# A change to a kernel

A Trainium2 kernel in raw Bass. Each change is traced through the code before it is run; then its result is given, and at the end why.

## The inputs

From the reference program:

~~~python
kernel_name = 'mk_seq_postln_d1_jaxref_r8_e421c1'
~~~

The reference program's inputs, by name, type and shape:

~~~text
L0_attn_x: float32 [4, 256, 512]
L0_attn_wq: float32 [512, 512]
L0_attn_wk: float32 [512, 512]
L0_attn_wv: float32 [512, 512]
L0_attn_wo: float32 [512, 512]
L0_ffn_w_gate: float32 [1376, 512]
L0_ffn_w_up: float32 [1376, 512]
L0_ffn_w_down: float32 [512, 1376]
~~~

## The kernel

This version passes the check below. Parts that the changes do not touch are left out, as marked.

~~~python
import concourse.bass as bass
from concourse import mybir
from contextlib import ExitStack
F32 = mybir.dt.float32
F32R = mybir.dt.float32r
BF16 = mybir.dt.bfloat16
ALU = mybir.AluOpType
ACT = mybir.ActivationFunctionType
P = 128
B, T, C, H, D = 4, 256, 512, 32, 16
INTER = 1376
NI = -(-INTER // P)
NT = T // P
NTT = B * NT
NC = C // P
SW = 3 * P
BIG = 1.0e30
HUGE = 3.0e38
SLOT = 8 * D
SROWS = 6 * D
QPAIR = 2
OCT = 8
PAIRS = H // QPAIR
OCTS = H // OCT
# ... lines 25 to 30 stand in the diff
PIECE1, PIECE2 = 2, 5
QUARTER = 0.25
TO_HALVES = 2.0 ** 23 - 512
# ... lines 34 to 36 left out
HALF = 512
NHALF = B * T // HALF
K_ID = 0
# ... lines 40 to 75 stand in the diff
    with ctx:
        def sb(name, shape, dt, where=ctx):
            return where.enter_context(nc.sbuf_tensor(name, shape, dt))
        K = sb("K", [P, NK], F32)
        ident = K[:, K_ID:K_ID + P]
        Y03 = sb("Y03", [P, 4 * C], F32)
        XH, XR, XL = [None] * 2, [None] * 2, [None] * 2
# ... lines 83 to 92 left out
        ph1 = ctx.enter_context(ExitStack())
        WQH = sb("WQH", [P, 3, NC, C], F32R, ph1)
        WQL = sb("WQL", [P, 3, NC, C], F32R, ph1)
# ... lines 96 to 99 left out
        T1 = sb("T1", [P, 2, C], F32, ph1)
        RQ = sb("RQ", [P, 4, C], F32, ph1)
        QS = sb("QS", [P, 2, NT, H // 2 * P], BF16, ph1)
        QT = [sb(f"QT{o}", [P, 2, OCT, T], BF16, ph1) for o in range(OCTS)]
# ... lines 104 to 124 stand in the diff
        with ExitStack() as ph3:
            d_sb = sb("d_sb", [P, 2, C], F32, ph3)
            d_c = sb("d_c", [P, 2, C], F32, ph3)
            d_a = sb("d_a", [P, 2, C], F32, ph3)
# ... lines 129 to 147 left out
        IQ = sb("IQ", [P, NI * B * T], F32R)
        DH = sb("DH", [P, NI, C], F32R)
        DL = sb("DL", [P, NI, C], F32R)
        bank = [ctx.enter_context(nc.psum_tensor(f"bank{i}", [P, 512], F32)) for i in range(4)]
# ... lines 152 to 162 stand in the diff
        S = {n: ctx.enter_context(nc.semaphore("s_" + n)) for n in names}
        block = ctx.enter_context(nc.Block())
        def wait(eng, name, value):
            if not (isinstance(value, int) and value <= 0):
                eng.wait_ge(S[name], value)
# ... lines 168 to 173 stand in the diff
        @block.sync
        def _(sp):
            def load_xt(b):
                wait(sp, "proj", (b - 1) * 4)
                wait(sp, "vals", (b - 1) * NT)
                sp.dma_start(XR[b % 2][:, :, :], xT[b].rearrange("(c p) t -> p c t", p=P)).then_inc(S[f"xt_in{b % 2}"], 16)
            def load_xn(b):
                wait(sp, "y_out", b * NT)
                sp.dma_start(RES[:, :, :], x[b].rearrange("(t p) c -> p t c", p=P)).then_inc(S["xn_in"], 16)
            def stacks(k):
                b, o = divmod(k, OCTS)
                wait(sp, "stt", OCT * (k - OCTS) + OCT)
                for a in range(2):
                    for t in range(NT):
                        sp.wait_ge(S["lo"], b * 8 + (o // 2) * 4 + a * NT + t + 1)
                        sp.dma_start_transpose(QT[o][:, a, :, t * P:(t + 1) * P],
                                               QS[:, a, t, (o % 2) * OCT * P:(o % 2 + 1) * OCT * P]).then_inc(S[f"stk{o}"], 16)
            def load_gu(i, slot):
                sp.wait_ge(S["vals"], NT * B)
                wait(sp, "gu_lo", i - 1)
                sp.dma_start(gu_raw[:, slot, :], wgu[bass.ds(i, 1)].rearrange("o p n -> p (o n)")).then_inc(S[f"gu_in{slot}"], 16)
            def load_wd(i, slot):
                wait(sp, "wd_lo", i - 1)
# ... lines 197 to 238 left out
                sp.wait_ge(S["z_out"], t + 1)
                sp.dma_start(out[t * P:(t + 1) * P, :], o[:, t % 2, :]).then_inc(S[f"stored{t % 2}"], 16)
            for r in range(2):
# ... lines 242 to 251 stand in the diff
            def split_wd(i, slot):
                pool.wait_ge(S["wd_hi"], i + 1)
                at = bass.ds(i, 1)
                nc.gpsimd.tensor_tensor(DL[:, at, :].rearrange("p o n -> p (o n)"), wd_raw[:, slot, :],
                                        DH[:, at, :].rearrange("p o n -> p (o n)").bitcast(F32), ALU.subtract).then_inc(S["wd_lo"], 1)
            def x_lo(n):
                pool.wait_ge(S["xh"], n)
                nc.gpsimd.tensor_tensor(XL[n % 2][:, :, :], XR[n % 2][:, :, :], XH[n % 2][:, :, :].bitcast(F32), ALU.subtract).then_inc(S["xl"], 1)
            def rest(n, half, m):
                pool.wait_ge(S["hi"], n * 8 + half * 4 + m + 1)
                nc.gpsimd.tensor_tensor(rotated(m, half), rotated(m, half), slots(n, m, half, slice(PIECE1, PIECE1 + 1)), ALU.subtract).then_inc(S["rest"], 1)
# ... lines 263 to 268 stand in the diff
                b, s = divmod(g, PAIRS)
                if b < B:
                    for m in {1: [0], 2: [1], 3: [2], 4: [3]}.get(s, []):
                        rest(b, 1, m)
# ... lines 273 to 278 stand in the diff
                    rstd(b - 2, s // 2)
                if g in GU_STEPS:
                    i = GU_STEPS.index(g)
# ... lines 282 to 297 left out
            for t in range(NTT):
                pool.wait_ge(S["z_var"], t + 1)
                nc.gpsimd.tensor_tensor(mz[:, t % 2, 3:4], mz[:, t % 2, 2:3], K[:, K_HALF:K_HALF + 1], ALU.pow).then_inc(S["z_rstd"], 1)
        @block.scalar
        def _(act):
            def w_hi(u):
                w, c, n = UNITS[u]
                act.wait_ge(S[f"w_in{u}"], 16)
                nc.scalar.activation(WQH[:, w, c:c + n, :] if w < 3 else WOH[:, c:c + n, :], w_raw[:, w, c:c + n, :], ACT.Copy).then_inc(S["w_hi"], 1)
            def x_hi_first(c):
                act.wait_ge(S[f"x_in{c}"], 16)
                nc.scalar.activation(XH[0][:, c, :], XR[0][:, c, :], ACT.Copy).then_inc(S["xh0"], 1)
            def x_hi(n):
                act.wait_ge(S[f"xt_in{n % 2}"], (n + 1) // 2 * 16)
                wait(act, "proj", (n - 1) * 4)
                wait(act, "vals", (n - 1) * NT)
                nc.scalar.activation(XH[n % 2][:, :, :], XR[n % 2][:, :, :], ACT.Copy).then_inc(S["xh"], 1)
            def sine(n, m, at):
                a, t = divmod(m, NT)
                act.wait_ge(S["proj"], n * 4 + m + 1)
                wait(act, "rope", n * 4 + m - 1)
                sin = K[:, K_ROT + 4 * t + 2 * a + 1:K_ROT + 4 * t + 2 * a + 2]
                nc.scalar.activation(T1[:, m % 2, :], bank[at][:, :], ACT.Copy, scale=sin).then_inc(S["t1"], 1)
# ... lines 321 to 328 stand in the diff
                    wait(act, f"stk{i}" if half else f"stk{2 + i}", 64 * (n + half))
                at = (Q_AT, K_AT)[m // NT][0]
                nc.scalar.activation(slots(n, m, half, at), rotated(m, half).broadcast_to((P, H // 2, 3, D)), ACT.Copy).then_inc(S["hi"], 1)
            def second_piece(n, half, m):
                act.wait_ge(S["rest"], n * 8 + half * 4 + m + 1)
                at = (Q_AT, K_AT)[m // NT][1]
                nc.scalar.activation(slots(n, m, half, at), rotated(m, half).broadcast_to((P, H // 2, 2, D)), ACT.Copy).then_inc(S["mid"], 1)
# ... lines 336 to 342 stand in the diff
            def exps(p):
                wait(act, "pv", (2 * p - R_PTS) // 4 + 1)
# ... lines 345 to 359 stand in the diff
                nc.scalar.activation(YH[half][:, :, r * P:(r + 1) * P], bank[at][:, :].rearrange("p (c t) -> p c t", c=NC), ACT.Copy).then_inc(S["yh"], 1)
            def evacuate(item):
                kind, n, b, at = item[:4]
                if kind == "proj" and n < 4:
# ... lines 364 to 368 left out
                elif kind == "gate":
                    act.wait_ge(S["g_mm"], n + 1)
                    act.wait_ge(S["lo"], 8 * B)
                    nc.scalar.activation(f_sil[:, n, :], bank[at][:, :], ACT.Copy).then_inc(S["gu_out"], 1)
                elif kind == "up":
                    act.wait_ge(S["u_mm"], n + 1)
                    for i in range(OCTS):
                        act.wait_ge(S[f"stk{i}"], 64 * B)
                    nc.scalar.activation(f_v[:, n, :], bank[at][:, :], ACT.Copy).then_inc(S["gu_out"], 1)
            def split_gu(i, raw, slot, used):
                act.wait_ge(S[f"gu_in{raw}"], (i - raw) * 8 + 16)
                wait(act, "u_mm", used)
                nc.scalar.activation(GH[:, slot, :], gu_raw[:, raw, :], ACT.Copy).then_inc(S["gu_hi"], 1)
# ... lines 382 to 416 left out
            for g in range(STEPS):
                b, s = divmod(g, PAIRS)
                if LAG_M <= g <= NP + 1 and (g - LAG_M) % 4 == 0:
# ... lines 420 to 427 stand in the diff
                        if m:
                            second_piece(b, 1, m - 1)
                    if s == 4:
                        second_piece(b, 1, 3)
                if b + 1 < B:
                    for m in {9: [0], 10: [1], 11: [2], 12: [3]}.get(s, []):
                        first_piece(b + 1, 0, m)
                        if m:
                            second_piece(b + 1, 0, m - 1)
                    if s == 12:
# ... lines 438 to 446 stand in the diff
                    i = GU_STEPS.index(g)
                    split_gu(i, i % 2, i, 0)
            def silu(n, slot):
                src = f_sil[:, slot, :] if isinstance(n, int) and n < EARLY else bG[slot][:, :]
                act.wait_ge(S["g_mm"], n + 1)
                if isinstance(n, int) and n < EARLY:
                    act.wait_ge(S["gu_out"], 2 * n + 1)
                elif isinstance(n, int) and n < 4:
                    act.wait_ge(S["uv"], n - 1)
                nc.scalar.activation(f_sil[:, slot, :], src, ACT.Silu, scale=1.0 / 128).then_inc(S["sil"], 1)
            def magnitude_and_sign(n):
                act.wait_ge(S["f_clip"], n + 1)
                nc.scalar.activation(f_a[:, :], f_c[:, :], ACT.Abs).then_inc(S["f_abs"], 1)
# ... lines 460 to 466 stand in the diff
            for item in DENSE[-2:]:
                evacuate(item)
            magnitude_and_sign(1)
# ... lines 470 to 504 left out
        def _(dve):
            def w_lo(u):
# ... lines 507 to 509 left out
                hi, lo = (WQH[:, w, c, :], WQL[:, w, c, :]) if w < 3 else (WOH[:, c, :], WOL[:, c, :])
                nc.vector.tensor_tensor(lo, w_raw[:, w, c, :], hi.bitcast(F32), ALU.subtract).then_inc(S["w_lo"], 1)
            def rotate(n, m, at):
                a, t = divmod(m, NT)
                dve.wait_ge(S["t1"], n * 4 + m + 1)
                wait(dve, "lo", (n - 1) * 8 + 4 + m + 1)
                cos = K[:, K_ROT + 4 * t + 2 * a:K_ROT + 4 * t + 2 * a + 1]
                src = bank[at][:, :].rearrange("p (h e d) -> p h e d", e=2, d=D // 2)
                sn = T1[:, m % 2, :].rearrange("p (h e d) -> p h e d", e=2, d=D // 2)
                dst = RQ[:, m, :].rearrange("p (h e d) -> p h e d", e=2, d=D // 2)
                nc.vector.scalar_tensor_tensor(out=dst[:, :, 0, :], in0=src[:, :, 0, :], scalar=cos, in1=sn[:, :, 1, :],
                                               op0=ALU.mult, op1=ALU.subtract)
                nc.vector.scalar_tensor_tensor(out=dst[:, :, 1, :], in0=src[:, :, 1, :], scalar=cos, in1=sn[:, :, 0, :],
                                               op0=ALU.mult, op1=ALU.add).then_inc(S["rope"], 1)
            def third_piece(n, half, m):
                dve.wait_ge(S["mid"], n * 8 + half * 4 + m + 1)
                at = (Q_AT, K_AT)[m // NT][2]
                nc.vector.tensor_tensor(slots(n, m, half, at), rotated(m, half), slots(n, m, half, slice(PIECE2, PIECE2 + 1)), ALU.subtract).then_inc(S["lo"], 1)
            def maximum(p):
                g, u = divmod(2 * p, OCT)
                if u == 0:
                    wait(dve, "mp", g - 1)
                for half in range(2):
                    dve.wait_ge(S["sc"], 2 * p + half + 1)
                    for t, cols in ((0, slice(0, P)), (1, slice(P, SW))):
                        above = K[:, K_MASK + P:K_MASK + 2 * P] if t == 0 else K[:, K_MASK:K_MASK + 2 * P]
                        last = nc.vector.tensor_tensor_reduce(out=SM[:, half, cols], in0=s_pair[:, half, cols], in1=above, scale=1.0, scalar=HUGE,
                                                              op0=ALU.add, op1=ALU.min, accum_out=nb[:, g % 2, t, u + half:u + half + 1])
# ... lines 538 to 563 stand in the diff
                nc.vector.tensor_tensor(RES[:, t, :], bank[at][:, :], RES[:, t, :], ALU.add).then_inc(S["res"], 1)
                dve.wait_ge(S["res"], n * NT + t + 1)
                nc.vector.bn_stats(st[:, t, :], RES[:, t, :]).then_inc(S["ln_dve"], 1)
# ... lines 567 to 569 left out
                nc.vector.tensor_scalar(mv[:, t, 2:3], mv[:, t, 1:2], EPS, None, ALU.add).then_inc(S["ln_var"], 1)
            def layernorm(n, t):
                dve.wait_ge(S["ln_rstd"], n * NT + t + 1)
                nc.vector.tensor_scalar(y_tile(n * NT + t), RES[:, t, :], mv[:, t, 0:1], mv[:, t, 3:4],
                                        ALU.subtract, ALU.mult).then_inc(S["y_out"], 1)
            def y_lo(t, at):
                half, r = divmod(t, NTT // NHALF)
                dve.wait_ge(S["yh"], t + 1)
                nc.vector.tensor_tensor(YL[half][:, :, r * P:(r + 1) * P], bank[at][:, :].rearrange("p (c t) -> p c t", c=NC),
                                        YH[half][:, :, r * P:(r + 1) * P].bitcast(F32), ALU.subtract).then_inc(S["yl"], 1)
            def use(item):
# ... lines 581 to 590 stand in the diff
                    y_lo(n, at)
            strips = QS[:, :, :, :].rearrange("p a t (h k) -> p (a t) h k", k=P)
            nc.vector.memset(strips[:, :, :, SROWS:P], 0.0).then_inc(S["pads"], 1)
            dve.wait_ge(S["pads"], 1)
            own = QS[:, 1, :, :].rearrange("p t (o h k) -> p t o h k", h=OCT, k=P)
# ... lines 596 to 601 stand in the diff
                w_lo(c)
            w_lo(4)
# ... lines 604 to 610 left out
            nc.vector.tensor_tensor(XL[1][:, :, :], XR[1][:, :, :], XH[1][:, :, :].bitcast(F32), ALU.subtract).then_inc(S["xl1"], 1)
# ... lines 612 to 618 left out
            for g in range(STEPS):
# ... lines 620 to 627 left out
                if b + 1 < B:
                    for m in {11: [0], 12: [1], 13: [2, 3]}.get(s, []):
# ... lines 630 to 637 stand in the diff
                early = isinstance(n, int) and n < EARLY
                dve.wait_ge(S["sil"], n + 1)
                dve.wait_ge(S["gu_out" if early else "u_mm"], 2 * n + 2 if early else n + 1)
                nc.vector.tensor_tensor(f_v[:, v, :], f_sil[:, slot, :], f_v[:, v, :] if early else bU[slot][:, :], ALU.mult).then_inc(S["uv"], 1)
            def whole(src, halves, wholes, sem, count):
                nc.vector.tensor_scalar(halves, src, -QUARTER, TO_HALVES, ALU.add, ALU.add).then_inc(S[sem], 1)
                dve.wait_ge(S[sem], count + 1)
                nc.vector.tensor_scalar(wholes, halves, TO_WHOLES, FROM_WHOLES, ALU.add, ALU.add).then_inc(S[sem], 1)
                dve.wait_ge(S[sem], count + 2)
            def truncate(n, at, v):
                dve.wait_ge(S["uv"], n + 1)
                nc.vector.tensor_scalar(f_c[:, :], f_v[:, v, :], -128.0, 127.0, ALU.max, ALU.min).then_inc(S["f_clip"], 1)
                dve.wait_ge(S["f_abs"], n + 1)
# ... lines 651 to 667 stand in the diff
            silu_up(3, 1, 3)
            truncate(2, 2 * B * T, 2)
            truncate(3, 3 * B * T, 3)
# ... lines 671 to 684 left out
            def second_layernorm(t):
# ... lines 686 to 689 left out
                nc.vector.tensor_scalar(o[:, r, :], z[:, r, :], mz[:, r, 0:1], mz[:, r, 3:4], ALU.subtract, ALU.mult).then_inc(S["z_out"], 1)
            for t in range(NTT):
# ... lines 692 to 698 left out
                nc.vector.tensor_tensor(z[:, r, :], d_n[:, r, 1, :], d_s[:, r, :], ALU.mult).then_inc(S["o_dve"], 1)
                dve.wait_ge(S["o_dve"], t * 4 + 1)
                nc.vector.tensor_tensor(z[:, r, :], z[:, r, :], y_tile(t), ALU.add).then_inc(S["o_dve"], 1)
# ... lines 702 to 706 left out
                nc.vector.tensor_scalar(mz[:, r, 2:3], mz[:, r, 1:2], EPS, None, ALU.add).then_inc(S["z_var"], 1)
            second_layernorm(NTT - 1)
        @block.tensor
        def _(pe):
            def product(dst, c, ah, al, bh, bl):
                nc.tensor.matmul(dst, ah, bh, start=(c == 0), stop=False)
                nc.tensor.matmul(dst, ah, bl, start=False, stop=False)
                return nc.tensor.matmul(dst, al, bh, start=False, stop=(c == NC - 1))
# ... lines 715 to 730 stand in the diff
            def strips(dst, slot, k, which):
                for c in which:
                    last = weights_by_y(dst, slot, k, c, 0)
                return last
            def dense(item, c):
                what, n, m, at = item[:4]
                dst = bank[at]
                if c == 0:
                    bank_free(item)
                if what == "proj":
                    w, t = divmod(n, NT)
                    if m == 0:
                        pe.wait_ge(S["xl0"], c + 1)
                    elif c == 0 and m == 1:
                        pe.wait_ge(S["xl1"], 1)
                    elif c == 0:
                        pe.wait_ge(S["xl"], m - 1)
                    pe.wait_ge(S["w_lo"], c + 1 if w == 0 else NC + 2 * (w - 1) + c // 2 + 1)
                    tok = slice(t * P, (t + 1) * P)
                    last = product(dst[:, :], c, XH[m % 2][:, c, tok], XL[m % 2][:, c, tok], WQH[:, w, c, :], WQL[:, w, c, :])
                    done = "proj" if w < 2 else "vals"
# ... lines 752 to 758 stand in the diff
                elif what in ("gate", "up"):
                    if c == 0:
                        pe.wait_ge(S["gu_lo"], n + 1)
                        pe.wait_ge(S["yl"], NTT // 2)
                    last = weights_by_y(dst, n, what == "up", c, 0)
                    done = "g_mm" if what == "gate" else "u_mm"
                else:
                    pe.wait_ge(S["y_out"], n + 1)
                    for i in range(NC):
                        last = nc.tensor.transpose(dst[:, i * P:(i + 1) * P], y_tile(n)[:, i * P:(i + 1) * P], ident)
# ... lines 769 to 799 stand in the diff
                o = j // 4
                if j % 4 == 0:
                    pe.wait_ge(S[f"stk{o}"], 64 * (b + 1))
                for half in range(2):
                    wait(pe, "mx", 2 * p + half - 1)
                    q = QT[o][0:SROWS, 0, (2 * j + half) % OCT, :]
                    k = QT[o][0:SROWS, 1, (2 * j + half) % OCT, :]
                    to = s_pair[:, half, :]
                    nc.tensor.matmul(to[:, 0:P], q[:, 0:P], k[:, 0:P], start=True, stop=True)
                    nc.tensor.matmul(to[:, P:SW], q[:, P:T], k[:, 0:T], start=True, stop=True).then_inc(S["sc"], 1)
            def shifted(p):
# ... lines 811 to 814 left out
                for half in range(2):
                    wait(pe, "pr", 2 * p + half - 1)
                    q = QT[g % OCTS][0:MROWS, 0, (2 * j + half) % OCT, :]
                    k = QT[g % OCTS][0:MROWS, 1, (2 * j + half) % OCT, :]
                    to = st_pair[:, half, :]
                    nc.tensor.matmul(to[:, 0:T], maskb[:, 0, :], identb[:, :, :], start=True, stop=False)
                    nc.tensor.matmul(to[:, P:T], k[:, P:T], q[:, P:T], start=False, stop=False)
                    nc.tensor.matmul(to[:, 0:P], k[:, 0:P], q[:, 0:P], start=False, stop=True)
# ... lines 823 to 830 stand in the diff
                for key, to, blocks in ((0, slice(0, T), slice(0, 3, 2)), (1, slice(P, T), slice(1, 2))):
# ... lines 832 to 838 stand in the diff
                pe.wait_ge(S["gu_lo"], i + 1)
                if not (isinstance(n, int) and n < 4):
                    pe.wait_ge(S["sil"], n - 1)
                for c in range(NC):
                    last = weights_by_y(bG[bank], slot, 0, c, half)
                last.then_inc(S["g_mm"], 1)
            def up(n, slot, half, bank):
                if not (isinstance(n, int) and n < 4):
                    pe.wait_ge(S["uv"], n - 1)
# ... lines 848 to 856 stand in the diff
                        dense(item, c)
            for item in DENSE[2 * NT:4 * NT]:
                for c in range(NC):
                    dense(item, c)
            pe.wait_ge(S["ident"], 1)
# ... lines 862 to 867 stand in the diff
                if LAG_M <= g <= NP + 1 and (g - LAG_M) % 4 == 0:
                    maxima((g - LAG_M) // 4)
                if LAG_ST <= g < NP + LAG_ST:
                    shifted(g - LAG_ST)
                if g >= LAG_PV and g % 2 == 0:
                    pv((g - LAG_PV) // 2)
                for item in DENSE:
                    k, n = g - item[4], item[5]
# ... lines 876 to 903 stand in the diff
                up(n, n - NS, 1, n % 2)
            with pe.Fori(NS, NI - 1, 2) as i:
# ... lines 906 to 912 left out
            for t in range(NTT):
                wait(pe, "d_out", t - 1)
                for i in range(NI):
# ... lines 916 to 925 left out
                    last = nc.tensor.matmul(bD[t % 2][:, :], a, DL[:, i, :], start=False, stop=(i == NI - 1))
                last.then_inc(S["dn"], 1)
def kernel(**inputs):
# ... lines 929 to 931 left out
    def pairs_apart(w):
        return w.reshape(H, D // 2, 2, C).transpose(0, 2, 1, 3).reshape(C, C)
    def padded(w):
# ... lines 935 to 941 stand in the diff
    k = np.zeros((P, NK), np.float32)
    k[:, K_ID:K_ID + P] = np.eye(P)
    k[:, K_MASK + P:K_MASK + 2 * P] = np.triu(np.full((P, P), BIG), 1)
    theta = np.arange(T, dtype=np.float32).reshape(NT, P)
    for t in range(NT):
# ... lines 947 to 952 stand in the diff
        v = np.ascontiguousarray(v)
        arrays[name] = v
        args.append(nc.dram_tensor(name, v.shape, mybir.dt.from_np(v.dtype), kind="ExternalInput").ap())
# ... lines 956 to 959 left out
~~~

## The check

Each version is built for the chip and then run in the instruction-level simulator with its race detector on. The run must end, and the outputs must be finite and agree with the reference within bounds. A version can fail by a data race, a semaphore race, a deadlock, NaN or inf, wrong values, a read of memory that it has not written, or a refusal by the build. The simulator fills memory that was never written with NaN and refuses most reads of bytes that still belong to an earlier tile.

## Change 1, to the kernel above

~~~diff
--- before.py
+++ after.py
@@ -25,6 +25,10 @@
 NP = B * PAIRS
 NO = B * OCTS
 NQ = NP // 2
+V_ODD = H // 2 * 2 * D
+V_ROW = 2 * V_ODD + 2 * D
+SWAP = [(i + D) % (2 * D) for i in range(2 * D)]
+MCOLS = 72
 MROWS = SROWS + 2 * OCT
 Q_AT = (slice(0, 3), slice(3, 6, 2), slice(4, 5))
 K_AT = (slice(2, 5), slice(1, 6, 4), slice(0, 1))
@@ -40,36 +44,35 @@
 K_MASK = K_ID + P
 K_ROT = K_MASK + 2 * P
 K_HALF = K_ROT + 4 * NT
-NK = K_HALF + 1
+K_LOW = K_HALF + 1
+K_HIGH = K_LOW + 1
+NK = K_HIGH + 1
 LAG_ST, LAG_PV, LAG_M = 7, 10, 5
 STEPS = NP + LAG_PV - 1
-R_PTS = 8
+R_PTS = 10
 DENSE = [("proj", m, 0, (0, 1, 4, 5, 0, 1)[m], -1, 0) for m in range(6)] + [("proj", 4 + t, 1, 2 + t, -1, 0) for t in range(NT)]
-TURN = []
 for b in range(B):
     g = b * PAIRS
     if b:
-        DENSE += [("outp", 1, b - 2, 1, g, 2)] if b > 1 else []
+        DENSE += [("outp", 1, b - 2, 1, g - 1, 2)] if b > 1 else []
     if b + 1 < B:
         DENSE += [("proj", m, b + 1, m % 2, g + 1 + 2 * m, 2) for m in range(6 if b else 4)]
     else:
         DENSE += [("yt", 0, 0, 0, g, 1), ("yt", 1, 0, 1, g + 2, 1), ("yt", 2, 0, 0, g + 3, 1), ("yt", 3, 0, 1, g + 5, 1)]
         DENSE += [("gate", 0, 0, 0, g + 7, 2), ("up", 0, 0, 1, g + 9, 2), ("gate", 1, 0, 0, g + 11, 2), ("up", 1, 0, 1, g + 12, 2)]
     if b:
-        DENSE += [("outp", 0, b - 1, 0, g + 14, 2)]
-        TURN += [(kind, n, b - 1, g + at) for kind, n, at in (("back", 0, 1), ("back", 1, 3), ("chan", 0, 5), ("back", 2, 9), ("back", 3, 11), ("chan", 1, 13))]
-DENSE += [("outp", 1, B - 2, 1, NP, 2), ("yt", 4, 0, 0, NP + 4, 1), ("yt", 5, 0, 1, NP + 5, 1),
+        DENSE += [("outp", 0, b - 1, 0, g + 13, 2)]
+DENSE += [("outp", 1, B - 2, 1, NP - 1, 2), ("yt", 4, 0, 0, NP + 3, 1), ("yt", 5, 0, 1, NP + 4, 1),
           ("outp", 0, B - 1, 0, STEPS, 0), ("outp", 1, B - 1, 1, STEPS, 0), ("yt", 6, 0, 0, STEPS, 0), ("yt", 7, 0, 1, STEPS, 0)]
-TURN += [("back", 0, B - 1, NP + 1), ("back", 1, B - 1, NP + 3), ("chan", 0, B - 1, NP + 5),
-         ("back", 2, B - 1, STEPS), ("back", 3, B - 1, STEPS), ("chan", 1, B - 1, STEPS)]
+PIECE_STEPS = (2, 3, 6, 10)
 GU_STEPS = (3 * PAIRS - 1, 3 * PAIRS + 1, 3 * PAIRS + 8, 3 * PAIRS + 12)
 EARLY = 2
 def chunks(item):
     return NC if item[0] in ("proj", "outp", "gate", "up") else 1
 def ended(g):
     return [i for i in DENSE if i[5] and i[4] + i[5] - 1 == g]
-def turned(g):
-    return [i for i in TURN if i[3] == g]
+def split_at(g):
+    return [b * OCTS + c for b in range(B) for c in range(OCTS) if (b + 1) * PAIRS + PIECE_STEPS[c] == g]
 UNITS = [(0, c, 1) for c in range(NC)] + [(w, c, 2) for w in (1, 2, 3) for c in range(0, NC, 2)]
 def layer(nc, xT, x, wqkvo, wgu, wd, consts, out):
     ctx = ExitStack()
@@ -104,21 +107,23 @@
         with ExitStack() as ph0:
             w_raw = sb("w_raw", [P, 4, NC, C], F32, ph0)
         PTS = sb("PTS", [P, R_PTS, SW], F32, ph1)
-        OT = sb("OT", [P, H // 4, T], F32, ph1)
-        ON = sb("ON", [P, NT, C], F32, ph1)
+        ON = sb("ON", [P, NC, T], F32, ph1)
         OH = sb("OH", [P, NC, T], F32R, ph1)
         OL = sb("OL", [P, NC, T], F32R, ph1)
-        V = sb("V", [P, 2, NT, H, 32], F32, ph1)
+        VE = sb("VE", [P, T], F32, ph1)
+        DE = sb("DE", [P, T], F32, ph1)
+        DX = sb("DX", [P, T], F32, ph1)
+        DP = sb("DP", [P, T], F32, ph1)
+        MT = sb("MT", [P, 2, T], BF16, ph1)
+        V = sb("V", [P, 2, NT, V_ROW], F32, ph1)
         WOH = sb("WOH", [P, NC, C], F32R, ph1)
         WOL = sb("WOL", [P, NC, C], F32R, ph1)
         RES = sb("RES", [P, NT, C], F32, ph1)
-        MT = sb("MT", [P, 2, T], BF16, ph1)
-        MP = sb("MP", [P, 2, NT, 2, OCT], BF16, ph1)
+        MP = sb("MP", [P, 2, NT, MCOLS], BF16, ph1)
         nb = sb("nb", [P, 2, NT, OCT], F32, ph1)
         identb = sb("identb", [P, NT, P], BF16, ph1)
         maskb = sb("maskb", [P, NT, P], BF16, ph1)
         SM = sb("SM", [P, 2, SW], BF16, ph1)
-        rden = sb("rden", [P, 4, H // 2], F32, ph1)
         mv = sb("mv", [P, NT, 8], F32, ph1)
         st = sb("st", [P, NT, 6], F32, ph1)
         ph1.close()
@@ -152,11 +157,11 @@
         s_pair = ctx.enter_context(nc.psum_tensor("s_pair", [P, 2, 512], F32))
         st_pair = ctx.enter_context(nc.psum_tensor("st_pair", [P, 2, 512], F32))
         bank += [s_pair[:, 0, :], s_pair[:, 1, :], st_pair[:, 0, :], st_pair[:, 1, :]]
-        bAV, bTR = bank[2], bank[3]
+        bEV, bOD = bank[2], bank[3]
         bD, bG, bU = bank[2:4], bank[4:6], bank[6:8]
         names = """w_in0 w_in1 w_in2 w_in3 w_in4 w_in5 w_in6 w_in7 w_in8 w_in9 k_in x_in0 x_in1 x_in2 x_in3 xh0 xl0 xl1 xt_in0 xt_in1 xn_in gu_in0 gu_in1 wd_in0 wd_in1
                    ident mask pads v_init w_hi w_lo xh xl
-                   proj vals t1 rope hi rest mid lo v_sb stk0 stk1 stk2 stk3 sc mx mp0 mp mt_t mt_c mq0 mq1 stt pr pv ot ob rd on oT oh ol yp
+                   proj vals t1 rope hi rest mid lo v_sb stk0 stk1 stk2 stk3 sc mx mp0 mp mt_t mt_c mq0 mq1 stt pr pv ev dx od rd dp on oh ol yp
                    res ln_dve ln_var ln_rstd y_out yt yh yl
                    gu_hi gu_lo wd_hi wd_lo g_mm u_mm gu_out sil uv f_clip f_abs f_sgn f_whole iq
                    dn d_out o_clip o_abs o_sgn o_whole o_dve z_var z_rstd z_out stored0 stored1""".split()
@@ -168,6 +173,10 @@
         def slots(n, m, half, at):
             a, t = divmod(m, NT)
             return QS[:, a, t, :].rearrange("p (h k d) -> p h k d", k=8, d=D)[:, :, at, :]
+        def own_values(i, t):
+            return V[:, i, t, :].rearrange("p (q n) -> p q n", q=2)[:, :, 0:V_ODD].rearrange("p q (h k) -> p q h k", k=2 * D)[:, :, :, 0:D]
+        def max_slots(r):
+            return MP[:, r, :, 0:2 * OCT].rearrange("p t (k h) -> p t k h", k=2)
         def rotated(m, half):
             heads = slice(half * (H // 2), (half + 1) * (H // 2))
             return RQ[:, m, :].rearrange("p (h o d) -> p h o d", o=1, d=D)[:, heads, :, :]
@@ -242,10 +251,11 @@
                 sp.wait_ge(S[f"stored{r}"], 16 * NTT // 2)
         @block.gpsimd
         def _(pool):
+            nc.gpsimd.memset(T1[:, 0, :], 0.0).then_inc(S["v_init"], 1)
             for i in range(2):
-                nc.gpsimd.memset(V[:, i, :, :, :], 0.0).then_inc(S["v_init"], 1)
-                pool.wait_ge(S["v_init"], 2 * i + 1)
-                nc.gpsimd.memset(V[:, i, :, :, D:D + 1], 1.0).then_inc(S["v_init"], 1)
+                for first, at in ((0, D), (V_ODD, 0)):
+                    ones = V[:, i, :, first:first + V_ODD].rearrange("p t (h k) -> p t h k", k=2 * D)[:, :, :, at:at + D]
+                    nc.gpsimd.memset(ones, 1.0).then_inc(S["v_init"], 1)
             def split_gu(i, raw, slot):
                 pool.wait_ge(S["gu_hi"], i + 1)
                 nc.gpsimd.tensor_tensor(GL[:, slot, :], gu_raw[:, raw, :], GH[:, slot, :].bitcast(F32), ALU.subtract).then_inc(S["gu_lo"], 1)
@@ -263,6 +273,15 @@
             def rstd(n, t):
                 pool.wait_ge(S["ln_var"], n * NT + t + 1)
                 nc.gpsimd.tensor_tensor(mv[:, t, 3:4], mv[:, t, 2:3], K[:, K_HALF:K_HALF + 1], ALU.pow).then_inc(S["ln_rstd"], 1)
+            def normalise(o):
+                c = o % OCTS
+                pool.wait_ge(S["dp"], o + 1)
+                pool.wait_ge(S["od"], o + 1)
+                nc.gpsimd.tensor_tensor(ON[:, c, :], ON[:, c, :], DP[:, :], ALU.mult).then_inc(S["on"], 1)
+            def chan_lo(o):
+                c = o % OCTS
+                pool.wait_ge(S["oh"], o + 1)
+                nc.gpsimd.tensor_tensor(OL[:, c, :], ON[:, c, :], OH[:, c, :].bitcast(F32), ALU.subtract).then_inc(S["ol"], 1)
             for m in range(4):
                 rest(0, 0, m)
             for g in range(STEPS):
@@ -273,6 +292,10 @@
                 if b + 1 < B:
                     for m in {9: [0], 10: [1], 11: [2], 12: [3]}.get(s, []):
                         rest(b + 1, 0, m)
+                if g > LAG_PV + 2 and (g - LAG_PV - 3) % 4 == 0:
+                    normalise((g - LAG_PV - 3) // 4)
+                for k in split_at(g):
+                    chan_lo(k)
                 if b + 2 < B and s == 14:
                     x_lo(b + 2)
                 if b > 1 and s in (0, 2):
@@ -321,8 +344,8 @@
             def values(n, t, at):
                 act.wait_ge(S["vals"], n * NT + t + 1)
                 wait(act, "pv", (n - 1) * (H // 4))
-                act.wait_ge(S["v_init"], 4)
-                nc.scalar.activation(V[:, n % 2, t, :, 0:D], bank[at][:, :].rearrange("p (h d) -> p h d", d=D), ACT.Copy).then_inc(S["v_sb"], 1)
+                act.wait_ge(S["v_init"], 5)
+                nc.scalar.activation(own_values(n % 2, t), bank[at][:, :].rearrange("p (q h d) -> p q h d", q=2, d=D), ACT.Copy).then_inc(S["v_sb"], 1)
             def first_piece(n, half, m):
                 act.wait_ge(S["rope"], n * 4 + m + 1)
                 for i in range(2):
@@ -336,7 +359,7 @@
             def max_out(g):
                 act.wait_ge(S["mt_t"], g + 1)
                 wait(act, f"mq{g % 2}", 16 * (g // 2))
-                nc.scalar.activation(MT[0:2 * OCT, g % 2, :], bAV[0:2 * OCT, T:T + P].bitcast(BF16), ACT.Copy).then_inc(S["mt_c"], 1)
+                nc.scalar.activation(MT[0:2 * OCT, g % 2, :], bEV[0:2 * OCT, T:2 * T], ACT.Copy).then_inc(S["mt_c"], 1)
                 act.wait_ge(S["mt_c"], g + 1)
                 act.dma_start(QT[g % OCTS][SROWS:MROWS, 0, :, :],
                               MT[0:2 * OCT, g % 2, :].rearrange("p (o t) -> p o t", o=1).broadcast_to((2 * OCT, OCT, T))).then_inc(S[f"mq{g % 2}"], 16)
@@ -345,15 +368,16 @@
                 for half in range(2):
                     act.wait_ge(S["stt"], 2 * p + half + 1)
                     nc.scalar.activation(PTS[:, (2 * p + half) % R_PTS, :], st_pair[:, half, 0:SW], ACT.Exp, scale=-1.0).then_inc(S["pr"], 1)
-            def pv_out(q):
-                act.wait_ge(S["pv"], q + 1)
-                n, g = divmod(q, H // 4)
-                wait(act, "ob", n * 4 - (NT if g < H // 8 else 0))
-                nc.scalar.activation(OT[:, g, :], bAV[:, 0:T], ACT.Copy).then_inc(S["ot"], 1)
-            def chan_hi(n, k):
-                act.wait_ge(S["oT"], n * 2 + k + 1)
+            def even_out(o):
+                act.wait_ge(S["pv"], 2 * o + 1)
+                wait(act, "od", o)
+                nc.scalar.activation(VE[:, :], bEV[:, 0:T], ACT.Copy, scale=K[:, K_LOW:K_LOW + 1])
+                nc.scalar.activation(DE[:, :], bEV[:, 0:T], ACT.Copy, scale=K[:, K_HIGH:K_HIGH + 1]).then_inc(S["ev"], 1)
+            def chan_hi(o):
+                n, c = divmod(o, OCTS)
+                act.wait_ge(S["on"], o + 1)
                 wait(act, "yp", n * NT)
-                nc.scalar.activation(OH[:, 2 * k:2 * k + 2, :], bTR[:, :].rearrange("p (c t) -> p c t", c=2), ACT.Copy).then_inc(S["oh"], 1)
+                nc.scalar.activation(OH[:, c, :], ON[:, c, :], ACT.Copy).then_inc(S["oh"], 1)
             def y_hi(t, at):
                 half, r = divmod(t, NTT // NHALF)
                 act.wait_ge(S["yt"], t + 1)
@@ -420,8 +444,8 @@
                     max_out((g - LAG_M) // 4)
                 if LAG_ST <= g < NP + LAG_ST:
                     exps(g - LAG_ST)
-                if g >= LAG_PV and g % 2 == 0:
-                    pv_out((g - LAG_PV) // 2)
+                if g >= LAG_PV and (g - LAG_PV) % 4 == 0:
+                    even_out((g - LAG_PV) // 4)
                 if b < B:
                     for m in {1: [0], 2: [1], 3: [2], 4: [3]}.get(s, []):
                         first_piece(b, 1, m)
@@ -438,9 +462,8 @@
                         second_piece(b + 1, 0, 3)
                 if b + 2 < B and s == 13:
                     x_hi(b + 2)
-                for item in turned(g):
-                    if item[0] == "chan":
-                        chan_hi(item[2], item[1])
+                for k in split_at(g):
+                    chan_hi(k)
                 for item in ended(g):
                     evacuate(item)
                 if g in GU_STEPS:
@@ -460,7 +483,7 @@
                 nc.scalar.activation(f_s[:, :], f_c[:, :], ACT.Sign).then_inc(S["f_sgn"], 1)
             silu(0, 0)
             silu(1, 1)
-            chan_hi(B - 1, 1)
+            chan_hi(NO - 1)
             magnitude_and_sign(0)
             silu(2, 0)
             silu(3, 1)
@@ -538,26 +561,36 @@
                     last.then_inc(S["mx"], 1)
             def max_pieces(g):
                 dve.wait_ge(S["mx"], OCT * g + OCT)
+                dve.wait_ge(S["pads"], 3)
                 wait(dve, "mt_t", g - 1)
-                r = g % 2
-                nc.vector.tensor_scalar(MP[:, r, :, 0, :], nb[:, r, :, :], -1.0, None, ALU.mult).then_inc(S["mp0"], 1)
+                r, slot = g % 2, max_slots(g % 2)
+                nc.vector.tensor_scalar(slot[:, :, 0, :], nb[:, r, :, :], -1.0, None, ALU.mult).then_inc(S["mp0"], 1)
                 dve.wait_ge(S["mp0"], g + 1)
-                nc.vector.scalar_tensor_tensor(out=MP[:, r, :, 1, :], in0=nb[:, r, :, :], scalar=-1.0, in1=MP[:, r, :, 0, :],
+                nc.vector.scalar_tensor_tensor(out=slot[:, :, 1, :], in0=nb[:, r, :, :], scalar=-1.0, in1=slot[:, :, 0, :],
                                                op0=ALU.mult, op1=ALU.subtract).then_inc(S["mp"], 1)
-            def normalise(n, u):
-                half, t = divmod(u, NT)
-                dve.wait_ge(S["ob"], n * 4 + u + 1)
-                src = bTR[:, :].rearrange("p (h d) -> p h d", d=32)
-                r = rden[:, u, :].rearrange("p (h o) -> p h o", o=1)
-                nc.vector.reciprocal(r, src[:, :, D:D + 1]).then_inc(S["rd"], 1)
-                wait(dve, "oT", n * 2)
-                dve.wait_ge(S["rd"], n * 4 + u + 1)
-                nc.vector.tensor_tensor(ON[:, t, half * (C // 2):(half + 1) * (C // 2)].rearrange("p (h d) -> p h d", d=D),
-                                        src[:, :, 0:D], r.broadcast_to((P, H // 2, D)), ALU.mult).then_inc(S["on"], 1)
-            def chan_lo(n, k):
-                dve.wait_ge(S["oh"], n * 2 + k + 1)
-                nc.vector.tensor_tensor(OL[:, 2 * k:2 * k + 2, :], bTR[:, :].rearrange("p (c t) -> p c t", c=2),
-                                        OH[:, 2 * k:2 * k + 2, :].bitcast(F32), ALU.subtract).then_inc(S["ol"], 1)
+            def merge(o):
+                n, c = divmod(o, OCTS)
+                low, high = K[:, K_LOW:K_LOW + 1], K[:, K_HIGH:K_HIGH + 1]
+                dve.wait_ge(S["pv"], 2 * o + 2)
+                dve.wait_ge(S["ev"], o + 1)
+                nc.vector.scalar_tensor_tensor(out=DX[:, :], in0=bOD[:, 0:T], scalar=low, in1=DE[:, :], op0=ALU.mult, op1=ALU.add).then_inc(S["dx"], 1)
+                wait(dve, "ol", o - OCTS + 1)
+                nc.vector.scalar_tensor_tensor(out=ON[:, c, :], in0=bOD[:, 0:T], scalar=high, in1=VE[:, :], op0=ALU.mult, op1=ALU.add).then_inc(S["od"], 1)
+                dve.wait_ge(S["dx"], o + 1)
+                nc.vector.reciprocal(DX[:, :], DX[:, :]).then_inc(S["rd"], 1)
+                dve.wait_ge(S["rd"], o + 1)
+                wait(dve, "on", o)
+                nc.vector.stream_shuffle(DP[:, :], DX[:, :], SWAP).then_inc(S["dp"], 1)
+            def normalise_last():
+                o, c = NO - 1, OCTS - 1
+                dve.wait_ge(S["dp"], o + 1)
+                dve.wait_ge(S["od"], o + 1)
+                nc.vector.tensor_tensor(ON[:, c, :], ON[:, c, :], DP[:, :], ALU.mult).then_inc(S["on"], 1)
+            def chan_lo_last():
+                o, c = NO - 1, OCTS - 1
+                dve.wait_ge(S["oh"], o + 1)
+                dve.wait_ge(S["ol"], o)
+                nc.vector.tensor_tensor(OL[:, c, :], ON[:, c, :], OH[:, c, :].bitcast(F32), ALU.subtract).then_inc(S["ol"], 1)
             def residual(n, t, at):
                 dve.wait_ge(S["xn_in"], n * 16 + 16)
                 dve.wait_ge(S["yp"], n * NT + t + 1)
@@ -581,10 +614,6 @@
                 kind, n, b, at = item[:4]
                 if kind == "proj" and n < 4:
                     rotate(b, n, at)
-                elif kind == "back":
-                    normalise(b, n)
-                elif kind == "chan":
-                    chan_lo(b, n)
                 elif kind == "outp":
                     residual(b, n, at)
                 elif kind == "yt":
@@ -596,6 +625,7 @@
             for h in range(OCT):
                 last = nc.vector.memset(own[:, :, :, h, SROWS + h:SROWS + h + OCT + 1:OCT], 1.0)
             last.then_inc(S["pads"], 1)
+            nc.vector.memset(MP[:, :, :, :], 0.0).then_inc(S["pads"], 1)
             for c in range(NC):
                 dve.wait_ge(S["xh0"], c + 1)
                 nc.vector.tensor_tensor(XL[0][:, c, :], XR[0][:, c, :], XH[0][:, c, :].bitcast(F32), ALU.subtract).then_inc(S["xl0"], 1)
@@ -630,8 +660,8 @@
                         third_piece(b + 1, 0, m)
                 if b > 1 and s in (1, 3):
                     layernorm(b - 2, s // 2)
-                for item in turned(g - 1):
-                    use(item)
+                if g > LAG_PV + 2 and (g - LAG_PV - 3) % 4 == 0:
+                    merge((g - LAG_PV - 3) // 4)
                 for item in ended(g - 1):
                     use(item)
             def silu_up(n, slot, v):
@@ -651,17 +681,17 @@
                 whole(f_a[:, :], f_n[:, 0, :], f_n[:, 1, :], "f_whole", n * 2)
                 dve.wait_ge(S["f_sgn"], n + 1)
                 nc.vector.tensor_tensor(IQ[:, bass.ds(at, HALF)], f_n[:, 1, :], f_s[:, :], ALU.mult).then_inc(S["iq"], 1)
-            normalise(B - 1, 2)
             silu_up(0, 0, 0)
-            normalise(B - 1, 3)
+            merge(NO - 1)
+            normalise_last()
             silu_up(1, 1, 1)
-            chan_lo(B - 1, 1)
+            chan_lo_last()
             truncate(0, 0, 0)
             residual(B - 1, 0, 0)
             residual(B - 1, 1, 1)
-            silu_up(2, 0, 2)
             for t in range(NT):
                 layernorm(B - 1, t)
+            silu_up(2, 0, 2)
             for item in DENSE[-2:]:
                 use(item)
             truncate(1, B * T, 1)
@@ -715,16 +745,12 @@
             def wait_read(item):
                 name, n, b = item[:3]
                 sem, count = {"proj": ("rope", 4 * b + n + 1) if n < 4 else ("v_sb", NT * b + n - 3), "outp": ("res", NT * b + n + 1),
-                              "yt": ("yl", n + 1), "gate": ("gu_out", 2 * n + 1), "up": ("gu_out", 2 * n + 2),
-                              "back": ("on", 4 * b + n + 1), "chan": ("ol", 2 * b + n + 1)}[name]
+                              "yt": ("yl", n + 1), "gate": ("gu_out", 2 * n + 1), "up": ("gu_out", 2 * n + 2)}[name]
                 pe.wait_ge(S[sem], count)
             def bank_free(item):
                 before = [i for i in DENSE[:DENSE.index(item)] if i[3] == item[3]]
                 if before:
                     wait_read(before[-1])
-            def turn_free(item):
-                if TURN.index(item):
-                    wait_read(TURN[TURN.index(item) - 1])
             def weights_by_y(dst, slot, k, c, half):
                 wh, wl = (m[:, slot, :].rearrange("p (k c n) -> p k c n", k=2, c=NC) for m in (GH, GL))
                 return product(dst[:, :], c, wh[:, k, c, :], wl[:, k, c, :], YH[half][:, c, :], YL[half][:, c, :])
@@ -752,7 +778,7 @@
                 elif what == "outp":
                     if c == 0:
                         pe.wait_ge(S["w_lo"], NC + 6)
-                        pe.wait_ge(S["ol"], m * 2 + 2)
+                    pe.wait_ge(S["ol"], m * OCTS + c + 1)
                     tok = slice(n * P, (n + 1) * P)
                     last = product(dst[:, :], c, OH[:, c, tok], OL[:, c, tok], WOH[:, c, :], WOL[:, c, :])
                     done = "yp"
@@ -769,31 +795,13 @@
                     done = "yt"
                 if c == chunks(item) - 1:
                     last.then_inc(S[done], 1)
-            def turn(item):
-                what, n, m, _ = item
-                turn_free(item)
-                if what == "back":
-                    half, t = divmod(n, NT)
-                    groups = H // 8
-                    pe.wait_ge(S["ot"], m * 2 * groups + (half + 1) * groups)
-                    for g in range(groups):
-                        last = nc.tensor.transpose(bTR[:, g * P:(g + 1) * P], OT[:, half * groups + g, t * P:(t + 1) * P], ident)
-                    last.then_inc(S["ob"], 1)
-                else:
-                    pe.wait_ge(S["on"], m * 4 + 2 * (n + 1))
-                    for i in range(2):
-                        for t in range(NT):
-                            last = nc.tensor.transpose(bTR[:, i * T + t * P:i * T + (t + 1) * P],
-                                                       ON[:, t, (2 * n + i) * P:(2 * n + i + 1) * P], ident)
-                    last.then_inc(S["oT"], 1)
             def maxima(g):
                 pe.wait_ge(S["mp"], g + 1)
                 if g == 0:
                     pe.wait_ge(S["v_sb"], 2 * NT)
-                wait(pe, "ot", (4 * g + LAG_M - 1 - LAG_PV) // 2 + 1)
+                wait(pe, "ev", g - 1)
                 for t in range(NT):
-                    last = nc.tensor.transpose(bAV[0:2 * OCT, T + t * P // 2:T + (t + 1) * P // 2].bitcast(BF16),
-                                               MP[:, g % 2, t, :, :].rearrange("p k h -> p (k h)"), identb[:, 0, :])
+                    last = nc.tensor.matmul(bEV[0:MCOLS, T + t * P:T + (t + 1) * P], MP[:, g % 2, t, :], identb[:, 0, :], start=True, stop=True)
                 last.then_inc(S["mt_t"], 1)
             def scores(p):
                 b, j = divmod(p, PAIRS)
@@ -823,8 +831,13 @@
                     nc.tensor.matmul(to[:, T:SW], k[:, 0:P], q[:, P:T], start=True, stop=True).then_inc(S["stt"], 1)
             def pv(q):
                 b, g = divmod(q, H // 4)
-                wait(pe, "ot", q)
-                wait(pe, "mt_c", min((2 * q + LAG_PV - LAG_M) // 4 + 1, NO))
+                o, odd = divmod(q, 2)
+                if odd:
+                    wait(pe, "od", o)
+                else:
+                    wait(pe, "ev", o)
+                    pe.wait_ge(S["mt_c"], min(o + 2, NO))
+                dst, slot = (bOD if odd else bEV), odd * V_ODD + g // 2 * 8 * D
                 pe.wait_ge(S["pr"], 4 * q + 4)
                 if g == 0:
                     pe.wait_ge(S["v_sb"], b * NT + NT)
@@ -832,7 +845,7 @@
                     for r in range(4):
                         h = 4 * g + r
                         probs = PTS[:, h % R_PTS, :].rearrange("p (k q) -> p k q", q=P)[:, blocks, :]
-                        last = nc.tensor.matmul(bAV[32 * r:32 * r + 32, to], V[:, b % 2, key, h, :], probs,
+                        last = nc.tensor.matmul(dst[32 * r:32 * r + 32, to], V[:, b % 2, key, slot + 2 * D * r:slot + 2 * D * (r + 1)], probs,
                                                 start=(key == 0), stop=(key == 1))
                 last.then_inc(S["pv"], 1)
             def gate(n, i, slot, half, bank):
@@ -848,9 +861,9 @@
                 for c in range(NC):
                     last = weights_by_y(bU[bank], slot, 1, c, half)
                 last.then_inc(S["u_mm"], 1)
-            pe.wait_ge(S["v_init"], 2)
-            for n in (16, 8):
-                nc.tensor.matmul(st_pair[:, 0, 0:32 * n], V[:, 0, 0, 0:4, :], V[:, 0, 0, 0:n, :], start=True, stop=True)
+            pe.wait_ge(S["v_init"], 1)
+            for n in (C, C // 2):
+                nc.tensor.matmul(st_pair[:, 0, 0:n], T1[:, 0, 0:P], T1[:, 0, 0:n], start=True, stop=True)
             for w in range(2):
                 for c in range(NC):
                     for item in DENSE[w * NT:(w + 1) * NT]:
@@ -862,6 +875,7 @@
             pe.wait_ge(S["mask"], 1)
             for at in (2, 3):
                 wait_read(DENSE[at])
+            last_outp = DENSE[-4:-2]
             for g in range(STEPS):
                 if g < NP:
                     scores(g)
@@ -876,28 +890,29 @@
                     if item[4] >= 0 and 0 <= k < n:
                         for c in range(chunks(item) * k // n, chunks(item) * (k + 1) // n):
                             dense(item, c)
-                for item in turned(g):
-                    turn(item)
-                if g == NP + 2:
+                if g in (NP + 1, NP + 2):
                     pe.wait_ge(S["mx"], 2 * NP)
-                    gate(2, 2, 2, 0, 0)
-                if g == NP + LAG_ST:
+                    pe.wait_ge(S["gu_lo"], 3)
+                    last = strips(bG[0], 2, 0, (0, 1) if g == NP + 1 else (2, 3))
+                    if g == NP + 2:
+                        last.then_inc(S["g_mm"], 1)
+                if g == NP + 4:
                     pe.wait_ge(S["gu_lo"], 4)
-                    strips(bG[1], 3, 0, (0, 1))
-            strips(bG[1], 3, 0, (2, 3)).then_inc(S["g_mm"], 1)
-            turn(TURN[-3])
+                    strips(bG[1], 3, 0, (0,))
+                if g in (NP + 5, NP + 6):
+                    for c in (0, 1):
+                        dense(last_outp[g - NP - 5], c)
+            for item in last_outp:
+                dense(item, 2)
+            strips(bG[1], 3, 0, (1, 2, 3)).then_inc(S["g_mm"], 1)
+            for item in last_outp:
+                dense(item, 3)
             pe.wait_ge(S["pr"], 2 * NP)
-            strips(bU[0], 2, 1, (0, 1))
-            turn(TURN[-2])
-            strips(bU[0], 2, 1, (2, 3)).then_inc(S["u_mm"], 1)
-            turn(TURN[-1])
-            strips(bU[1], 3, 1, (0, 1))
-            for item in DENSE[-4:-2]:
-                for c in range(chunks(item)):
-                    dense(item, c)
-            strips(bU[1], 3, 1, (2, 3)).then_inc(S["u_mm"], 1)
+            strips(bU[0], 2, 1, range(NC)).then_inc(S["u_mm"], 1)
+            strips(bU[1], 3, 1, (0,))
             for item in DENSE[-2:]:
                 dense(item, 0)
+            strips(bU[1], 3, 1, (1, 2, 3)).then_inc(S["u_mm"], 1)
             pe.wait_ge(S["yl"], NTT)
             for n in range(NS, 2 * NS):
                 gate(n, n - NS, n - NS, 1, n % 2)
@@ -935,7 +950,10 @@
         return np.concatenate([w, np.zeros((NI * P - INTER, C), w.dtype)])
     a = {k: np.asarray(v) for k, v in inputs.items()}
     xs = a["L0_attn_x"]
-    wqkvo = np.stack([pairs_apart(a["L0_attn_wq"]).T, pairs_apart(a["L0_attn_wk"]).T, a["L0_attn_wv"].T, a["L0_attn_wo"].T])
+    by_quad = np.arange(C).reshape(OCTS, 2, 4, D)
+    evens_first = by_quad.transpose(1, 0, 2, 3).reshape(C)
+    side_by_side = by_quad.transpose(0, 2, 1, 3).reshape(C)
+    wqkvo = np.stack([pairs_apart(a["L0_attn_wq"]).T, pairs_apart(a["L0_attn_wk"]).T, a["L0_attn_wv"].T[:, evens_first], a["L0_attn_wo"].T[side_by_side]])
     gu = np.stack([padded(a["L0_ffn_w_gate"]), padded(a["L0_ffn_w_up"])])
     gu = gu.reshape(2, NI, P, NC, P).transpose(1, 4, 0, 3, 2).reshape(NI, P, 2 * NC * P)
     wd = padded(a["L0_ffn_w_down"].T).reshape(NI, P, C)
@@ -947,6 +965,8 @@
         for j, v in enumerate((-D ** -0.5 * np.cos(theta[t]), -D ** -0.5 * np.sin(theta[t]), np.cos(theta[t]), np.sin(theta[t]))):
             k[:, K_ROT + 4 * t + j] = v
     k[:, K_HALF] = -0.5
+    k[:, K_HIGH] = np.arange(P) % (2 * D) >= D
+    k[:, K_LOW] = 1 - k[:, K_HIGH]
     nc = bacc.Bacc("TRN2", target_bir_lowering=False, num_devices=1)
     arrays, args = {}, []
     for name, v in (("xT", xs.transpose(0, 2, 1)), ("x", xs), ("wqkvo", wqkvo), ("wgu", gu), ("wd", wd), ("consts", k)):
~~~

### Trace

1. The diff in order.
 - Constants: V_ODD=512, V_ROW=1056, SWAP, MCOLS=72, K_LOW/K_HIGH; R_PTS 8 to 10; TURN removed; DENSE steps moved; `split_at` added.
 - SBUF: OT and rden go; ON is reshaped; VE, DE, DX, DP are added; V, MP and PTS grow.
 - PSUM: bAV/bTR become bEV/bOD (banks 2, 3). Semaphores ot, ob, oT go; ev, dx, od, dp come.
 - Helpers `own_values` and `max_slots`.
 - Pool: ones memsets, T1 memset, `normalise`, `chan_lo`.
 - ACT: `values`, `max_out`, `exps` (through R_PTS), `even_out`, `chan_hi`.
 - DVE: `max_pieces`, `merge`, last-octet helpers, MP memset; the tail is reordered.
 - PE: `outp` waits, `maxima`, `pv`, warm-up, the dense tail.
 - Host: weights permuted; two constant columns.

2. Space. OT loses 8192 bytes per partition and rden 256. VE, DE, DX, DP add 4096, PTS two slots of 1536 = 3072, V 16896-16384 = 512, MP 576-128 = 448, K 8. The net is -312 bytes, so the total shrinks.

3. Is every byte of V that `pv` reads written? Even slots start at g//2*128 + 32r: values at 0..15, ones at 16..31. Odd slots start at 512: ones at 0..15, and `own_values` splits the row in halves of 528, so values start at 528, which is 512+16. The largest odd slot ends at 512+384+128 = 1024. `values` waits `v_init` 5, and Pool makes 1+4 increments. Bytes 1024..1055 are unread. Closed.

4. Does `merge` pair numerator and denominator? Even quads put values in rows 0..15 of each 32 and the denominator in 16..31; odd quads the reverse. `ON = bOD*high + VE` and `DX = bOD*low + DE`, so DX holds each denominator in the opposite half, and SWAP turns (i+16)%32. The host's `evens_first` and `side_by_side` match this layout. The arithmetic agrees.

5. bEV is shared by `pv` (columns 0:256), `maxima` (256:512) and ACT. `maxima(g)` runs at step 4g+5; even readouts issued before it are o<=g-2, and `wait(pe, "ev", g - 1)` covers them. For g=2: step 13, `even_out(0)` from step 10, ev>=1. `pv(2o)` at step 10+4o waits `mt_c` o+2; maxima up to then are g<=o+1, so `max_out` has finished reading. It also waits ev>=o. For bOD, odd `pv` waits od>=o, and the earlier DX read sits ahead of the od increment in the DVE queue, which the Trainium skill's PSUM page describes as strict FIFO. The bank holds together. MP's padding columns are zeroed under `pads` 3 (the three increments are strips, ones, MP), and `max_out` reads only rows 0..15 of the 72.

6. PTS with R_PTS=10. The writer is `PTS[:, (2 * p + half) % R_PTS, :]`, called as `exps(g - LAG_ST)`, so p is global, 0..63. The reader is `b, g = divmod(q, H // 4)`, then `h = 4 * g + r` and `PTS[:, h % R_PTS, :]`; h restarts at 0 each batch. Do the two agree? With 8 slots, 32%8 = 0 and they did. With 10, 32%10 = 2. Batch 0 agrees: q=0 reads slots 0..3, heads 0..3. At q=8 (global heads 32..35) the writer used slots 2..5, while the reader takes 0..3, where slots 0 and 1 hold heads 30 and 31 of batch 0. From batch 1 on the probabilities belong to other heads.

7. Is this also unordered? The writer's guard is `wait(act, "pv", (2 * p - R_PTS) // 4 + 1)`, counted for the global mapping.
 - Batch 1, q=8 at step 26 reads slots 0..3. Slots 0 and 1 are next written by p=20 (heads 40, 41), which waits pv>=8, so not for q=8. It also waits `stt` 41 from `shifted(20)`, issued on PE at step 27, after `pv(8)`. The Trainium skill's TensorE page says matmuls complete in program order, so that pair is ordered by accident.
 - Batch 2, q=16 runs at step 42 and reads local h=0..3, slots 0..3. `exps(35)` runs at step 42 and writes heads 70 and 71 into slots 0 and 1. Its guard is (70-10)//4+1 = 16, so q=0..15 are done and q=16 is not. Its `stt` waits are 71 and 72 from `shifted(35)`, which PE issues before `pv(16)` in the same step.

8. Can `pv(16)` be ordered before or after `exps(35)` another way? `pv(16)` waits pr>=68 (heads up to 67, so `exps(33)`), ev>=8, mt_c>=10 and v_sb. `even_out(7)` belongs to step 38, and `max_out(9)` to step 41, before `exps(35)` in the ACT queue. None covers heads 70 and 71. In the other direction, ACT meets `even_out(8)`, with its wait on pv 17, only after `exps` in step 42. So ACT's write of slots 0 and 1 and PE's read of them have no order. Batch 3 has offset 96%10 = 6.

9. Remaining places. `normalise` waits dp and od; `merge` waits `on` before rewriting DP and `ol` before rewriting ON; the last octet runs on DVE with the same waits. The warm-up reads T1 after `v_init` 1. GpSimd touches only SBUF in the new helpers. No earlier failure appears in these.

10. Weighing. The ring of 10 does not divide 32 heads. The finite wrong values of batch 1 would show only at the comparison of outputs. The unordered access in batch 2 follows from the wait counts and exists on any schedule, so the race detector should stop the run before any comparison. Forecast: a data race on PTS between the exponentials and the `pv` matmuls, with wrong values behind it.

Verdict before the run: it fails with a data race (chance of passing: 3 in 100).

### Result

The version failed with a data race.

~~~text
RaceCondition: Single-core race (core 0)
WRITE(PTS) without proper synchronization with prior op READ(PTS) which is PE instruction #905, but this WRITE is only synchronized with PE instructions through #900.
Prior Instruction I-4254 :  PE Matmult wait:S[s_v_sb]>=6 out=[dt.float32@bank2_set:[[512, 32], [1, 256]]] in=[dt.float32@PTS_set:[[3840, 128], [256, 2], [1, 128]], dt.float32@V_set:[[4224, 128], [1, 32]]] start_tensor_calc=True stop_tensor_calc=False tile_size=(128, 32) tile_position=(0, 0) 
Current Instruction I-1081 : ACT Activation wait:S[s_stt]>=71 out=[dt.float32@PTS_set:[[3840, 128], [1, 384]]] in=[dt.float32@st_pair_set:[[1024, 128], [1, 384]], 0, -1, 0] func=ActivationFunctionType.Exp  update:S[s_pr]++1
~~~

## Trying a fix

Steps 6 to 8 found it. The PE read waiting `s_v_sb`>=6 is batch 2's `pv(16)`; the ACT write waiting `s_stt`>=71 is `exps(35)`, head 70, slot 0. With `R_PTS = 10`, the reader's `h` must be global, counted from `q`.

~~~diff
--- before.py
+++ after.py
@@ -844,5 +844,5 @@
                 for key, to, blocks in ((0, slice(0, T), slice(0, 3, 2)), (1, slice(P, T), slice(1, 2))):
                     for r in range(4):
-                        h = 4 * g + r
+                        h = 4 * q + r
                         probs = PTS[:, h % R_PTS, :].rearrange("p (k q) -> p k q", q=P)[:, blocks, :]
                         last = nc.tensor.matmul(dst[32 * r:32 * r + 32, to], V[:, b % 2, key, slot + 2 * D * r:slot + 2 * D * (r + 1)], probs,
~~~

Heads 4q to 4q+3 now sit where `exps` put them. Each write to a slot replaces head 2p-10 or 2p-9, both in quad (2p-10)//4, which the guard already counts; that `pv` is issued by step p+5 and `exps(p)` belongs to step p+7, so no wait becomes circular. `h` has no other use and no space changes. The remaining risk is a fault hidden behind the first: the `w_raw` overlay, the reordered tail or left-out lines. Chance of passing: 88 in 100.

The patched version passed the check.

The run confirms that the reader's global count cures the fault: it moves the reads to the slots that `exps` filled and adds no wait. The same edit mends the wrong heads from batch 1 on, which no failing run had shown. Nothing of the change is given up, and the printed code shows no other index into `PTS` to mend. The patched version was not run on a chip.

## Why change 1 failed

The code gives the rule: writer and reader must choose the same slot for the same head, and a write must be ordered after the last read of the head that it replaces. Before the change, 32 heads per batch were a multiple of the eight slots, so a count that restarted each batch chose the same slot.

A chip would be harmed too (not run): q=8 takes heads 30 and 31 for 32 and 33 whatever the timing, and in batch 2 the overwrite may land during the read.

The trace in hindsight. The forecast was right, by the true cause. Step 6 found the mismatched indices; steps 7 and 8 named the pair that the message reports. Their numbers hold on a recount: guard 16, `stt` 71, `pr` 68, `mt_c` 10, both at step 42. The space change of -312 bytes also holds.

Step 9 is false in "the last octet runs on DVE with the same waits": `chan_lo_last` adds `dve.wait_ge(S["ol"], o)`, which `chan_lo` lacks. Step 3 is false in "Bytes 1024..1055 are unread": those numbers count fp32 elements of a `V` row, not bytes; that `pv` does not read them stands.

Step 8 does not list the wait on `pr` in `shifted(35)`, which reaches 70 before `pv(16)`; it covers heads up to 69, so the conclusion stands. Its claim that no order exists also passes over the lines left out of `shifted`; the message bears it out.

To carry over. When a ring's length changes, check that writer and reader still choose the same slot for each item, and that the reuse guard counts the last read of the item that a write replaces. If one of writer and reader restarts its count per batch and the other does not, they agree in every batch only where the new length divides the items per batch.
